# A change to a kernel

A Trainium2 kernel in raw Bass. Each change is traced through the code before it is run; then its result is given, and at the end why.

## The inputs

From the reference program:

~~~python
kernel_name = 'mk_prb_d1_jaxref_r8_40f429'
~~~

The reference program's inputs, by name, type and shape:

~~~text
L0_attn_x: float32 [4, 512, 128]
L0_attn_Wq: float32 [128, 128]
L0_attn_bq: float32 [128]
L0_attn_Wk: float32 [128, 128]
L0_attn_bk: float32 [128]
L0_attn_Wv: float32 [128, 128]
L0_attn_bv: float32 [128]
L0_attn_Wo: float32 [128, 128]
L0_attn_bo: float32 [128]
L0_ffn_w_ln1: float32 [128]
L0_ffn_w_ln2: float32 [128]
L0_ffn_W_kvd: float32 [128, 32]
L0_ffn_W_qd: float32 [128, 32]
L0_ffn_W_ku: float32 [32, 64]
L0_ffn_W_qu: float32 [32, 64]
L0_ffn_W_vu: float32 [32, 128]
L0_ffn_W_ropeq: float32 [32, 64]
L0_ffn_W_ropek: float32 [128, 64]
L0_ffn_W_o: float32 [128, 128]
L0_ffn_Wg_s: float32 [128, 128]
L0_ffn_Wu_s: float32 [128, 128]
L0_ffn_Wd_s: float32 [128, 128]
L0_ffn_Wg_r: float32 [7, 128, 128]
L0_ffn_Wu_r: float32 [7, 128, 128]
L0_ffn_Wd_r: float32 [7, 128, 128]
L0_ffn_W_router: float32 [128, 7]
L0_ffn_routing_bias: float32 [7]
~~~

## The kernel

This version passes the check below. Parts that the changes do not touch are left out, as marked.

~~~python
from contextlib import ExitStack
import numpy as np
import concourse.bass as bass
from concourse import mybir
F32 = mybir.dt.float32
BF16 = mybir.dt.bfloat16
U32 = mybir.dt.uint32
ALU = mybir.AluOpType
ACT = mybir.ActivationFunctionType
AX = mybir.AxisListType
P = 128
B = 4
S = 512
D = 128
H = 16
HD = 8
HH = HD // 2
LAT = D // 4
NT = S // P
TILES = B * NT
CHUNK = 16
DIL = 3
PAIR = 2 * CHUNK
LPH = -(-S // DIL)
LPH_PAIRS = -(-LPH // PAIR)
SX = LPH_PAIRS * PAIR * DIL
ER = 7
NE = ER + 1
LN_EPS = 1e-5
RMS_EPS = 1e-5
SCALE = float(HD) ** -0.5
NEG = -1e30
TERMS = 6
STORES = (((0, 3, 0), (3, 2, 0), (5, 1, 0)),
          ((0, 3, 0), (3, 2, 1), (5, 1, 2)))
SLOT = 64
SHIFT_ROW = TERMS * HD
P_RING = 2
def columns(widths):
    at, found = 0, {}
    for name, width in widths:
        found[name] = slice(at, at + width)
        at += width
    return found, at
WIDE, WIDE_END = columns([(n, D) for n in ("Wq", "Wk", "Wv", "Wo")] + [("W_ropek", H * HH), ("W_o", D), ("W_router", ER)]
                         + [(n, 1) for n in ("bq", "bk", "bv", "w_ln1", "w_ln2")])
LATS, LAT_END = columns([("W_kvd", D), ("W_qd", D), ("W_ku", H * HH), ("W_qu", H * HH), ("W_ropeq", H * HH),
                         ("W_vu", D)])
BANKS = {"A": 2, "B": 3, "M": 2}
GROUPS = [[("local", g * PAIR, 1) for g in range(S // PAIR)],
          [("dilated", r + DIL * PAIR * g, DIL) for r in range(DIL) for g in range(LPH_PAIRS)]]
LTILES = [gs[n:n + 4] for gs in GROUPS for n in range(0, len(gs), 4)]
NLT = len(LTILES)
def score_units():
    units = []
    for i in range(NT):
        n = S // ((i + 1) * P)
        units += [(i, list(range(h, min(h + n, H)))) for h in range(0, H, n)]
    return units
UNITS = score_units()
def exp_units(g, j):
    n = max(1, 512 // (S - j * P))
    return [list(range(h, h + n)) for h in range(4 * g, 4 * g + 4, n)]
def merged(*parts):
    keyed = [(lo + (hi - lo) * (k + 0.5) / len(one), n, k, step)
             for n, (one, lo, hi) in enumerate(parts) for k, step in enumerate(one)]
    return [x[3] for x in sorted(keyed, key=lambda x: x[:3])]
def plan():
    def project(b):
        return [("LN", b), ("XT", b, 0), ("LK", b), ("LQ", b), ("XT", b, 1), ("MA", b, 0), ("MB", b, 0),
                ("MA", b, 1), ("MB", b, 1)]
    def maxima(b):
        return [("S", b, u) for u in range(len(UNITS))] + [("SHIFT", b)]
    def latent(b):
        steps, late = [], []
        for g in range(H // 4):
            for j in range(NT):
                units = [("E", b, g, j, u) for u in range(len(exp_units(g, j)))]
                steps += units[:1] + late + units[1:]
                late = [("PV", b, g, j)]
        return steps + late
    def residual(b):
        return [("Y", b, i) for i in range(NT)] + [("YT", b), ("X1", b), ("R2", b), ("R3", b), ("X2T", b), ("ROUTE", b),
                                                  ("PICK", b)]
    def local(b):
        stages = ["LV", "LS", "LR", "LO", "LY", "LT"]
        steps = []
        for k in range(NLT + len(stages) - 1):
            for s in reversed(range(len(stages))):
                if 0 <= k - s < NLT:
                    steps.append((stages[s], b, k - s))
        return steps + [("LW", b)]
    def experts(batches):
        moe = [(c, e) for c in batches for e in range(NE)]
        steps = []
        for n in range(len(moe) + 2):
            if n < len(moe):
                steps.append(("GU",) + moe[n])
            if 1 <= n <= len(moe):
                steps.append(("DOWN",) + moe[n - 1])
            if n >= 2:
                steps.append(("ADD",) + moe[n - 2])
        return steps
    first = project(0)
    steps = first[:4] + [("KD", 0), ("WF",)] + first[4:] + [("STATS", 0), ("ST", 0), ("MV", 0)]
    steps += merged((maxima(0), 0.22, 0.88), (local(0), 0, 0.95), ([("STATS", 1)] + project(1), 0.3, 0.6),
                    ([("KD", 1)], 0.83, 0.83))
    for b in range(B - 1):
        window = [([("ST", b + 1), ("MV", b + 1)], 0, 0.06), (latent(b), 0, 1), (maxima(b + 1), 0.3, 0.92), (local(b + 1), 0.02, 0.8)]
        if b:
            window.append((residual(b - 1), 0.02, 0.5))
        if b + 2 < B:
            window.append((project(b + 2), 0.4, 0.75))
            window.append(([("KD", b + 2)], 0.68, 0.68))
        else:
# ... lines 116 to 120 left out
def bank_uses(step):
    kind = step[0]
    if kind in ("S", "LS", "DOWN"):
        return [("A", step)]
    if kind == "E":
        return [("B", step)]
    if kind == "GU":
        return [("B", step + (m,)) for m in range(2)]
    if kind in ("WF", "XT", "LQ", "LK", "MA", "MB", "MV", "SHIFT", "Y", "YT", "X1", "LV", "LO", "LY", "LT", "LW",
                "X2T", "ROUTE"):
        return [("M", step)]
    return []
class Ring:
    def __init__(self, steps, name):
        uses = [use for step in steps for ring, use in bank_uses(step) if ring == name]
        self.bank = {use: n % BANKS[name] for n, use in enumerate(uses)}
        self.count = {use: n // BANKS[name] + 1 for n, use in enumerate(uses)}
def numbers(steps, kinds):
    return {s: n + 1 for n, s in enumerate([s for s in steps if s[0] in kinds])}
def as_bf16(a):
    bits = np.ascontiguousarray(a, np.float32).view(np.uint32).astype(np.uint64)
    return ((bits + 0x7FFF + ((bits >> 16) & 1)) >> 16).astype(np.uint16)
def constants():
# ... lines 144 to 146 left out
    row_chunk = (np.arange(P)[:, None] // CHUNK) % 2
    col_chunk = (np.arange(H * PAIR)[None, :] // CHUNK) % 2
    pair = np.where(row_chunk != col_chunk, NEG, 0.0).astype(np.float32)
    inv = 1.0 / np.float32(10000.0) ** (np.arange(0, HH, 2, dtype=np.float32) / np.float32(HH))
# ... lines 151 to 156 left out
    return {
        "c_eye": eye,
        "c_masks": as_bf16(np.concatenate([eye, causal, causal.T, pair], axis=1)),
        "c_rope": np.stack([np.tile(np.repeat(t, H // 2, axis=0), (2, 1)) for t in (cosT, sinT)], axis=1),
        "c_rows": as_bf16(np.repeat([[1.0], [1.0], [0.0], [0.0]], H // 2 * S, axis=1)),
        "c_experts": np.broadcast_to(np.arange(8, dtype=np.float32), (P, 8)).copy(),
    }
def build(nc, io, out):
    steps = plan()
    rings = {name: Ring(steps, name) for name in BANKS}
    where = {use: (ring, rings[ring].bank[use], rings[ring].count[use])
             for step in steps for ring, use in bank_uses(step)}
    ls_no, lo_no = numbers(steps, {"LS"}), numbers(steps, {"LO"})
    pv_no = numbers(steps, {"PV"})
    gu_no, add_no = numbers(steps, {"GU"}), numbers(steps, {"ADD"})
    downs = [step for step in steps if step[0] == "DOWN"]
    with ExitStack() as ctx:
        def sb(name, shape, dt=F32):
            return ctx.enter_context(nc.sbuf_tensor(name, shape, dt))
        def psum(name, shape):
            return ctx.enter_context(nc.psum_tensor(name, shape, F32))
        def sem(name):
            return ctx.enter_context(nc.semaphore(name))
# ... lines 180 to 194 left out
        w_up_lat = lat[:, 2 * D:]
        w_mla = sb("w_mla", [P, 2, 2, 2, HD, H // 2])
        w_mla_v = sb("w_mla_v", [P, D])
        on_all = sb("on_all", [P, D + ER])
# ... lines 199 to 204 left out
        xrT = sb("xrT", [P, B, S])
        x2T = xrT
        stats = sb("stats", [P, TILES, 6])
        mv = sb("mv", [P, TILES, 2])
        nrm = sb("nrm", [P, 8, TILES])
        half = sb("half", [P, 2, TILES])
        qT = sb("qT", [P, 2, SX])
        kT = sb("kT", [P, SX])
        k_diag = sb("k_diag", [P, H, SX])
        v_tile = sb("v_tile", [P, 2, H, HD])
        v_loc = sb("v_loc", [P, 2, 4, H, HD + 1])
        p_loc = sb("p_loc", [P, 2, 512])
        pT_loc = sb("pT_loc", [P, 2, 512])
        row_max = sb("row_max", [P, H])
        oT_loc = sb("oT_loc", [P, 512])
        y_loc = sb("y_loc", [P, D])
        rden = sb("rden", [P, H])
        attnT = sb("attnT", [P, SX])
        rot = sb("rot", [P, 2, S])
        turned = sb("turned", [P, S])
        parts = sb("parts", [P, 2, 3, S], BF16)
        rest = sb("rest", [P, S])
        k_stack = [sb(f"k_stack{i}", [P, H // 2, S], BF16) for i in range(2)]
        q_stack = [sb(f"q_stack{i}", [P, H // 2, 2, S], BF16) for i in range(2)]
        neg_max = sb("neg_max", [P, 2, H // 2, NT])
        shift = sb("shift", [H * NT, 2, P], BF16)
        v_mla = sb("v_mla", [P, 2, NT, H, HD + 1])
        p_mla = sb("p_mla", [P, P_RING, 4, S])
        oT_mla = sb("oT_mla", [P, 4, S])
# ... lines 234 to 245 left out
        parts_dram = nc.dram_tensor("parts_dram", [B, 2, 2, TERMS, HD * H // 2, S], BF16, kind="Internal").ap()
        shift_dram = nc.dram_tensor("shift_dram", [B, 2, H * NT, P], BF16, kind="Internal").ap()
# ... lines 248 to 252 left out
        experts_in = sem("experts_in")
        k_ones_in = [sem(f"k_ones_in{i}") for i in range(2)]
        k_diag_in = sem("k_diag_in")
        parts_out = sem("parts_out")
        stacks_in = sem("stacks_in")
        shift_out = sem("shift_out")
        shift_in = sem("shift_in")
        out_done = sem("out_done")
        set_up = sem("set_up")
        zeroed = sem("zeroed")
        diag_zeroed = sem("diag_zeroed")
        xn_ready = sem("xn_ready")
        x2_ready = sem("x2_ready")
        sqrt_in, sqrt_out = sem("sqrt_in"), sem("sqrt_out")
        full = {name: [sem(f"full_{name}{i}") for i in range(n)] for name, n in BANKS.items()}
        drained = {name: [sem(f"drained_{name}{i}") for i in range(n)] for name, n in BANKS.items()}
        pv_done, c_drained = sem("pv_done"), sem("c_drained")
        v_spread = sem("v_spread")
        loc_exp = sem("loc_exp")
        loc_turned = sem("loc_turned")
        rot_ready = sem("rot_ready")
        rounded, rest_ready = sem("rounded"), sem("rest_ready")
        split_ready = sem("split_ready")
        gate_ready = sem("gate_ready")
        hid_ready = sem("hid_ready")
        added = sem("added")
        logits_ready, logits_exp = sem("logits_ready"), sem("logits_exp")
        tails_ready = sem("tails_ready")
        sum_ready = sem("sum_ready")
        v_step, g_step, s_step = sem("v_step"), sem("g_step"), sem("s_step")
        def tokens(first, step, n=PAIR):
            return slice(first, first + step * (n - 1) + 1, step)
        def runs(tile):
            found = []
            for n, (_, first, step) in enumerate(tile):
                if found and found[-1][2] + found[-1][1] * PAIR * step == first:
                    found[-1][1] += 1
                else:
                    found.append([n, 1, first, step])
            return found
        def bank_of(use):
            ring, i, _ = where[use]
            return banks[ring][i]
        def wait_full(eng, use):
            ring, i, n = where[use]
            eng.wait_ge(full[ring][i], n)
        def wait_drained(eng, use):
            ring, i, n = where[use]
            eng.wait_ge(drained[ring][i], n)
        def wait_free(eng, use):
            ring, i, n = where[use]
            if n > 1:
                eng.wait_ge(drained[ring][i], n - 1)
        def full_by(ins, use):
            ins.then_inc(full[where[use][0]][where[use][1]], 1)
        def drained_by(ins, use):
            ins.then_inc(drained[where[use][0]][where[use][1]], 1)
        E_PER_B = NT * (H // 4)
        STACK_IN = 16 * 6
        ACT_CLEARS = 12
        block = ctx.enter_context(nc.Block())
        @block.sync
        def _(sp):
            xv = io["x"].rearrange("b (i p) d -> p b i d", p=P)
            def load_x(b):
                sp.dma_start(x[:, b * NT:(b + 1) * NT, :], xv[:, b]).then_inc(x_in[b], 16)
# ... lines 319 to 328 left out
            for step in steps:
                kind, b = step[0], step[1] if len(step) > 1 else 0
                if kind == "KD":
# ... lines 332 to 335 left out
                    else:
                        wait_full(sp, ("LS", b - 1, NLT - 1))
                    for h in range(H):
                        rows = slice(HD * h, HD * h + HD)
                        sp.dma_start(k_diag[rows, h, :], kT[rows, :]).then_inc(k_diag_in, 16)
                if kind == "MB":
                    side = step[2]
                    sp.wait_ge(split_ready, 2 * b + side + 1)
                    for hp in range(2):
                        for t0, nt, part in STORES[side]:
# ... lines 346 to 349 left out
                            sp.dma_start(parts_dram[b, side, hp, t0:t0 + nt].rearrange("t p n -> p t n"),
                                         src).then_inc(parts_out, 16)
                if kind == "ST" and b < 2:
                    sp.wait_ge(zeroed, b + 1)
# ... lines 354 to 357 left out
                if kind == "ST":
                    sp.wait_ge(parts_out, 16 * 6 * 2 * (b + 1))
                    if b >= 2:
                        wait_full(sp, ("E", b - 2, H // 4 - 1, NT - 1, 0))
# ... lines 362 to 379 left out
                if kind == "WX":
                    wait_full(sp, ("LS", B - 1, NLT - 1))
                    for n, name in enumerate(("Wg", "Wu", "Wd")):
                        sp.dma_start(w_exp[:, 0, n, :], io[name + "_s"]).then_inc(experts_in, 16)
                        sp.dma_start(w_exp[:, 1:, n, :], io[name + "_r"].rearrange("e p i -> p e i")).then_inc(experts_in, 16)
                if kind == "ADD" and step[2] == NE - 1:
                    sp.wait_ge(added, add_no[step])
                    sp.dma_start(out.rearrange("b (i p) d -> p b i d", p=P)[:, b],
                                 x[:, b * NT:(b + 1) * NT, :]).then_inc(out_done, 16)
            sp.wait_ge(out_done, 16 * B)
        @block.gpsimd
        def _(pool):
            own = [0]
            def link(ins):
                own[0] += 1
                ins.then_inc(g_step, 1)
                pool.wait_ge(g_step, own[0])
            def root(n, batches, rows=2):
                c = slice(batches[0] * NT, (batches[-1] + 1) * NT)
                pool.wait_ge(sqrt_in, n)
                nc.gpsimd.tensor_tensor(nrm[:, 6:6 + rows, c], nrm[:, 4:4 + rows, c], half[:, 0:rows, c],
                                        ALU.pow).then_inc(sqrt_out, 1)
                pool.wait_ge(sqrt_out, n)
            link(nc.gpsimd.memset(half[:], 0.5))
            link(nc.gpsimd.memset(k_diag[:, ACT_CLEARS:, :], 0.0))
            pool.sem_inc(diag_zeroed, 1)
            root(1, range(1))
            def clear(i):
                nc.gpsimd.memset(k_stack[i][:].bitcast(F32), 0.0)
                nc.gpsimd.memset(q_stack[i][:].bitcast(F32), 0.0).then_inc(zeroed, 1)
                pool.wait_ge(zeroed, i + 1)
            clear(0)
            for step in steps:
                if step == ("STATS", 0):
                    root(2, range(1, B))
                if step[0] == "LV":
                    _, b, l = step
                    t = NLT * b + l
                    wait_drained(pool, step)
                    if t == 0:
                        pool.wait_ge(set_up, 3)
                    if t >= 2:
                        wait_full(pool, ("LO", (t - 2) // NLT, (t - 2) % NLT))
                    for j in range(len(LTILES[l])):
                        rows = slice(PAIR * j, PAIR * j + PAIR)
                        link(nc.gpsimd.tensor_copy(v_loc[rows, t % 2, j, :, 0:HD], v_tile[rows, t % 2, :, :]))
                    pool.sem_inc(v_spread, 1)
                if step[0] == "R2":
                    root(step[1] + 3, [step[1]], 1)
                if step == ("MB", 1, 0):
                    clear(1)
                if step[0] == "MB" and step[1] > 0:
                    _, b, side = step
                    n = 2 * b + side + 1
                    pool.wait_ge(rot_ready, n)
                    pool.wait_ge(split_ready, n - 1)
                    pool.wait_ge(parts_out, 16 * 6 * (n - 2))
                    whole = rot[:, side, :]
                    hi, mid, lo = (parts[:, side, t, :] for t in range(3))
                    link(nc.gpsimd.tensor_copy(hi, whole))
                    link(nc.gpsimd.tensor_tensor(rest[:], whole, hi, ALU.subtract))
                    link(nc.gpsimd.tensor_copy(mid, rest[:]))
                    nc.gpsimd.tensor_tensor(lo, rest[:], mid, ALU.subtract).then_inc(split_ready, 1)
                    pool.wait_ge(split_ready, n)
        @block.scalar
        def _(act):
            nc.scalar.memzero(k_diag[:, 0:ACT_CLEARS, :]).then_inc(diag_zeroed, 1)
            act.wait_ge(wide_in, 16)
            def drain(use, dst, src, bias=None, scale=None):
                wait_full(act, use)
                if bias is None and scale is None:
                    ins = nc.scalar.copy(dst, src)
                elif bias is None:
                    ins = nc.scalar.activation(dst, src, ACT.Copy, scale=scale)
                else:
                    ins = nc.scalar.activation(dst, src, ACT.Identity, bias=bias)
                drained_by(ins, use)
            for step in steps:
                kind, b = step[0], step[1] if len(step) > 1 else 0
# ... lines 459 to 462 left out
                elif kind == "LQ":
                    if b >= 2:
                        wait_full(act, ("LS", b - 2, NLT - 1))
                    drain(step, qT[:, b % 2, 0:S], bank[:], bias=cols[:, 0:1])
                elif kind == "LK":
                    if b:
                        act.wait_ge(k_diag_in, 16 * H * b)
                    drain(step, kT[:, 0:S], bank[:], bias=cols[:, 1:2])
                elif kind == "MV":
                    if b >= 2:
                        act.wait_ge(pv_done, E_PER_B * (b - 1))
                    if b < 2:
                        act.wait_ge(set_up, 3)
                    drain(step, v_mla[:, b % 2, :, :, 0:HD], bank[:].rearrange("p (i h d) -> p i h d", i=NT, h=H))
                elif kind == "MB" and b == 0:
                    side = step[2]
                    act.wait_ge(rot_ready, side + 1)
                    nc.scalar.copy(parts[:, side, 0, :], rot[:, side, :]).then_inc(rounded, 1)
                    act.wait_ge(rest_ready, side + 1)
                    nc.scalar.copy(parts[:, side, 1, :], rest[:]).then_inc(rounded, 1)
                elif kind == "YT":
                    drain(step, yT_mla, bank[:])
                elif kind == "LV":
                    t = NLT * b + step[2]
                    if t >= 2:
                        act.wait_ge(v_spread, t - 1)
                    np_ = PAIR * len(LTILES[step[2]])
                    drain(step, v_tile[0:np_, t % 2, :, :], bank[0:np_, 0:D].rearrange("p (h d) -> p h d", h=H))
                elif kind == "LS":
                    t = NLT * b + step[2]
                    np_ = PAIR * len(LTILES[step[2]])
                    wait_drained(act, step)
                    nc.scalar.activation(p_loc[0:np_, t % 2, :], p_loc[0:np_, t % 2, :], ACT.Exp,
                                         scale=SCALE).then_inc(loc_exp, 1)
                elif kind == "LO":
                    drain(step, oT_loc[:], bank[:])
                elif kind == "X2T":
                    drain(step, x2T[:, b, :], bank[:], scale=cols[:, 4:5])
                elif kind == "E":
                    _, b, g, j, u = step
                    n, w = pv_no[("PV", b, g, j)], S - j * P
                    heads = exp_units(g, j)[u]
                    if n > P_RING and u == 0:
                        act.wait_ge(pv_done, n - P_RING)
                    wait_full(act, step)
                    src = bank[:, 0:w * len(heads)].rearrange("p (h q) -> p h q", q=w)
                    m = heads[0] - 4 * g
                    drained_by(nc.scalar.activation(p_mla[:, n % P_RING, m:m + len(heads), j * P:], src,
                                                    ACT.Exp, scale=SCALE), step)
                elif kind == "PV" and step[3] == NT - 1:
                    _, b, g, _ = step
                    act.wait_ge(pv_done, pv_no[step])
                    if b and g == 0:
                        wait_full(act, ("X1", b - 1))
                    nc.scalar.copy(oT_mla[:, g, :], bank_c[:]).then_inc(c_drained, 1)
                elif kind == "ROUTE":
                    act.wait_ge(logits_ready, b + 1)
                    nc.scalar.activation(rt[:, 1, :, 0:ER], rt[:, 0, :, 0:ER], ACT.Exp, scale=-1.0).then_inc(logits_exp, 1)
                elif kind == "GU":
                    n = gu_no[step]
                    wait_full(act, step + (0,))
                    if n > 2:
                        act.wait_ge(hid_ready, n - 2)
                    nc.scalar.activation(gate[n % 2], bank_of(step + (0,))[:], ACT.Tanh, scale=0.5).then_inc(gate_ready, 1)
        @block.vector
        def _(dve):
            own = [0]
            def link(ins):
                own[0] += 1
                ins.then_inc(v_step, 1)
                dve.wait_ge(v_step, own[0])
# ... lines 534 to 547 left out
            def end_statistics(batches, n):
                c = slice(batches[0] * NT, (batches[-1] + 1) * NT)
                dve.wait_ge(sqrt_out, n)
                link(nc.vector.reciprocal(nrm[:, 2, c], nrm[:, 6, c]))
                link(nc.vector.tensor_scalar(nrm[:, 1, c], nrm[:, 7, c], RMS_EPS, None, ALU.add))
                link(nc.vector.reciprocal(nrm[:, 3, c], nrm[:, 1, c]))
            link(nc.vector.memset(nrm[:, 4:6, :], 1.0))
            begin_statistics(range(1))
            for bank in banks["M"]:
                nc.vector.memset(bank[:], 0.0)
            nc.vector.memset(bank_c[:], 0.0)
            nc.vector.memset(xnT[:, :, S:], 0.0)
            nc.vector.memset(attnT[:, S:], 0.0).then_inc(set_up, 1)
            for n in range(2):
                link(nc.vector.memset(v_loc[:, n, :, :, :], 0.0))
                for j in range(4):
                    last = nc.vector.memset(v_loc[PAIR * j:PAIR * j + PAIR, n, j, :, HD:], 1.0)
            last.then_inc(set_up, 1)
            nc.vector.memset(v_mla[:, :, :, :, HD:], 1.0).then_inc(set_up, 1)
            dve.wait_ge(set_up, 3)
            end_statistics(range(1), 1)
            def outputs(step, dst, np_, den):
                o = bank_of(step)[0:np_, :].rearrange("p (h r) -> p h r", h=H)
                wait_full(dve, step)
                kind, b, i = step
                if i or b:
                    last = ((NLT if kind == "LY" else NT) - 1) if not i else i - 1
                    wait_drained(dve, (kind, b if i else b - 1, last))
                link(nc.vector.reciprocal(den[0:np_, :], o[:, :, HD]))
                drained_by(nc.vector.tensor_tensor(dst.rearrange("p (h d) -> p h d", h=H), o[:, :, 0:HD],
                                                   den[0:np_, :].unsqueeze(2).broadcast_to((np_, H, HD)), ALU.mult), step)
            for step in steps:
                kind, b = step[0], step[1] if len(step) > 1 else 0
                bank = bank_of(step) if step in where else None
                tb = slice(b * NT, (b + 1) * NT)
                if step == ("LK", 0):
                    dve.wait_ge(wide_in, 16)
# ... lines 585 to 592 left out
                elif kind == "WF":
# ... lines 594 to 598 left out
                    for e in range(2):
                        for side, plain, turn in ((0, ku, rk), (1, qu, rq)):
# ... lines 601 to 603 left out
                            nc.vector.tensor_copy(w_mla[:, side, 1, e, HH + part:], turn[:, e, 0:part])
                    drained_by(nc.vector.tensor_copy(w_mla_v[:], bank[:, 192:192 + D]), step)
                elif kind == "LN":
                    for t in range(b * NT, b * NT + NT):
                        last = nc.vector.tensor_scalar(xn[:, t, :], x[:, t, :], mv[:, t, 0:1], nrm[:, 2, t:t + 1],
                                                       ALU.subtract, ALU.mult)
                    last.then_inc(xn_ready, 1)
                    dve.wait_ge(xn_ready, 2 * b + 1)
                    for t in range(b * NT, b * NT + NT):
                        last = nc.vector.tensor_scalar(xr[:, t, :], xn[:, t, :], nrm[:, 3, t:t + 1], None, ALU.mult)
                    last.then_inc(xn_ready, 1)
                elif kind in ("MA", "MB"):
                    side, which = step[2], int(kind == "MB")
                    if b and which == 0:
                        dve.wait_ge(split_ready, 2 * (b - 1) + side + 1)
                    if which and 2 * b + side:
                        dve.wait_ge(rot_ready, 2 * b + side)
                    dve.wait_ge(rope_in, 16)
                    wait_full(dve, step)
                    dst = turned[:] if which else rot[:, side, :]
                    drained_by(nc.vector.tensor_tensor(dst, bank[:], rope[:, which, :], ALU.mult), step)
                    if which:
                        wait_drained(dve, step)
                        nc.vector.tensor_tensor(rot[:, side, :], rot[:, side, :], turned[:], ALU.add).then_inc(rot_ready, 1)
                    if which and b == 0:
                        if side:
                            dve.wait_ge(split_ready, side)
# ... lines 631 to 637 left out
                elif kind == "S":
# ... lines 639 to 642 left out
                    if len(heads) == 1:
                        dst = neg_max[:, heads[0] % 2, heads[0] // 2, i:i + 1]
                    else:
                        a0, na = heads[0] // 2, len(heads) // 2
                        dst = neg_max[:, :, a0:a0 + na, i].rearrange("p e a -> p a e")
                        src = src.rearrange("p (a e) k -> p a e k", e=2)
                    drained_by(nc.vector.tensor_reduce(dst, src, AX.X, ALU.max, negate=True), step)
                elif kind == "SHIFT":
                    wait_full(dve, step)
                    if b:
                        dve.wait_ge(shift_out, 16 * b)
                    link(nc.vector.tensor_copy(shift[:, 0, :], bank[0:H * NT, 0:P]))
                    drained_by(nc.vector.tensor_tensor(shift[:, 1, :], bank[0:H * NT, 0:P], shift[:, 0, :],
                                                       ALU.subtract), step)
                elif kind == "LS":
                    t = NLT * b + step[2]
                    np_ = PAIR * len(LTILES[step[2]])
                    sc = bank[0:np_, :].rearrange("p (h k) -> p h k", h=H)
                    wait_full(dve, step)
                    link(nc.vector.tensor_reduce(row_max[0:np_, :], sc, AX.X, ALU.max))
                    drained_by(nc.vector.tensor_tensor(p_loc[0:np_, t % 2, :].rearrange("p (h k) -> p h k", h=H), sc,
                                                       row_max[0:np_, :].unsqueeze(2).broadcast_to((np_, H, PAIR)),
                                                       ALU.subtract), step)
                elif kind == "LR":
                    t = NLT * b + step[2]
                    np_ = PAIR * len(LTILES[step[2]])
                    dve.wait_ge(loc_exp, ls_no[("LS", b, step[2])])
                    if t >= 2:
                        wait_full(dve, ("LO", (t - 2) // NLT, (t - 2) % NLT))
                    nc.vector.transpose(pT_loc[0:np_, t % 2, :], p_loc[0:np_, t % 2, :]).then_inc(loc_turned, 1)
                elif kind == "LY":
                    np_ = PAIR * len(LTILES[step[2]])
                    outputs(step, y_loc[0:np_, :], np_, rden)
                elif kind == "LT":
                    tile = LTILES[step[2]]
                    wait_full(dve, step)
                    if b and step[2] == 0:
                        wait_full(dve, ("LW", b - 1))
                    for n, (g0, ng, first, stp) in enumerate(runs(tile)):
                        dst = attnT[:, tokens(first, stp, PAIR * ng)]
                        src = bank[:, g0 * PAIR:(g0 + ng) * PAIR]
                        if tile[0][0] == "local":
                            last = nc.vector.tensor_scalar(dst, src, cols[:, 2:3], None, ALU.add)
                        else:
                            if step[2] == S // P and n == 0:
                                wait_drained(dve, ("LT", b, S // P - 1))
                            last = nc.vector.scalar_tensor_tensor(out=dst, in0=src, scalar=cols[:, 2:3], in1=dst,
                                                                  op0=ALU.add, op1=ALU.add)
                    drained_by(last, step)
                elif kind == "LW":
                    dve.wait_ge(late_in, 16 * 2)
# ... lines 694 to 779 left out
        def _(pe):
            pe.wait_ge(set_up, 3)
            pe.wait_ge(eye_in, 16)
            for step in steps:
# ... lines 784 to 811 left out
                    full_by(nc.tensor.matmul(bank[:], w_mla[:, step[2], int(kind == "MB")].rearrange("p e d a -> p (e d a)"), xrT[:, b, :], start=True,
                                             stop=True), step)
# ... lines 814 to 866 left out
                elif kind == "YT":
                    wait_drained(pe, ("Y", b, NT - 1))
                    for i in range(NT):
                        last = nc.tensor.transpose(bank[:, i * P:(i + 1) * P], y_mla[:, i, :], eye[:])
                    full_by(last, step)
                elif kind == "X1":
                    wait_drained(pe, ("YT", b))
                    for i in range(NT):
                        last = nc.tensor.matmul(bank[:, i * D:(i + 1) * D], yT_mla[:, i * P:(i + 1) * P], w_mla_o,
                                                start=True, stop=True)
                    full_by(last, step)
                elif kind == "LV":
                    for j, (_, first, stp) in enumerate(LTILES[step[2]]):
                        last = nc.tensor.matmul(bank[PAIR * j:PAIR * j + PAIR, 0:D], xnT[:, b % 2, tokens(first, stp)],
                                                w_attn[:, 2, :], start=True, stop=True, skip_group_check=True)
                    full_by(last, step)
                elif kind == "LS":
                    if step[2] == 0:
                        pe.wait_ge(k_diag_in, 16 * H * (b + 1))
                        wait_drained(pe, ("LQ", b))
                        if b == 0:
                            pe.wait_ge(masks_in, 16)
                            pe.wait_ge(tails_ready, 1)
                    t = NLT * b + step[2]
                    if t >= 2:
                        pe.wait_ge(loc_turned, t - 1)
                    np_ = PAIR * len(LTILES[step[2]])
                    nc.tensor.matmul(bank[0:np_, :], eye16[:, 0:np_], pair16, start=True, stop=False, skip_group_check=True)
                    for j, (_, first, stp) in enumerate(LTILES[step[2]]):
                        last = nc.tensor.matmul(bank[PAIR * j:PAIR * j + PAIR, :], qT[:, b % 2, tokens(first, stp)],
                                                k_diag[:, :, tokens(first, stp)], start=False, stop=True,
                                                skip_group_check=True)
                    full_by(last, step)
                elif kind == "LO":
                    t = NLT * b + step[2]
                    np_ = PAIR * len(LTILES[step[2]])
                    pe.wait_ge(loc_turned, lo_no[step])
                    pe.wait_ge(v_spread, t + 1)
                    for h in range(0, H, 4):
                        for j in range(len(LTILES[step[2]])):
                            for m in range(4):
                                c = h * PAIR + j * PAIR
                                last = nc.tensor.matmul(bank[32 * m:32 * m + HD + 1, c:c + PAIR],
                                                        v_loc[0:np_, t % 2, j, h + m, :],
                                                        pT_loc[0:np_, t % 2, (h + m) * PAIR:(h + m + 1) * PAIR],
                                                        start=True, stop=True, skip_group_check=True)
                    full_by(last, step)
                elif kind == "LY":
                    np_ = PAIR * len(LTILES[step[2]])
                    wait_drained(pe, ("LO", b, step[2]))
                    for g in range(4):
                        last = nc.tensor.transpose(bank[0:np_, g * P:(g + 1) * P], oT_loc[:, g * P:g * P + np_], eye[:])
                    full_by(last, step)
                elif kind == "LT":
                    np_ = PAIR * len(LTILES[step[2]])
                    wait_drained(pe, ("LY", b, step[2]))
                    full_by(nc.tensor.transpose(bank[:, 0:np_], y_loc[0:np_, :], eye[0:np_, 0:np_]), step)
                elif kind == "LW":
                    wait_drained(pe, ("LT", b, NLT - 1))
                    for i in range(NT):
                        last = nc.tensor.matmul(bank[:, i * D:(i + 1) * D], attnT[:, i * P:(i + 1) * P], w_attn[:, 3, :],
                                                start=True, stop=True)
                    full_by(last, step)
                elif kind == "ROUTE":
                    wait_drained(pe, ("X2T", b))
                    for i in range(NT):
                        last = nc.tensor.matmul(bank[:, i * ER:(i + 1) * ER], x2T[:, b, i * P:(i + 1) * P],
                                                w_router, start=True, stop=True)
                    full_by(last, step)
# ... lines 936 to 952 left out
_TURNED = ("Wq", "Wk", "Wv", "Wo", "W_kvd", "W_qd")
_NAMES = ["L0_attn_" + n for n in ("x", "Wq", "bq", "Wk", "bk", "Wv", "bv", "Wo", "bo")] + ["L0_ffn_" + n for n in (
    "w_ln1", "w_ln2", "W_kvd", "W_qd", "W_ku", "W_qu", "W_vu", "W_ropeq", "W_ropek", "W_o", "Wg_s", "Wu_s", "Wd_s",
    "Wg_r", "Wu_r", "Wd_r", "W_router", "routing_bias")]
def kernel(**inputs):
# ... lines 958 to 972 left out
    for name, a in laid.items():
        arrays[f"in_{name}"] = a
        io[name] = nc.dram_tensor(f"in_{name}", a.shape, _mybir.dt.from_np(a.dtype), kind="ExternalInput").ap()
    out = nc.dram_tensor("out_0", (B, S, D), _mybir.dt.float32, kind="ExternalOutput").ap()
# ... lines 977 to 980 left out
~~~

## The check

Each version is built for the chip and then run in the instruction-level simulator with its race detector on. The run must end, and the outputs must be finite and agree with the reference within bounds. A version can fail by a data race, a semaphore race, a deadlock, NaN or inf, wrong values, a read of memory that it has not written, or a refusal by the build. The simulator fills memory that was never written with NaN and refuses most reads of bytes that still belong to an earlier tile.

## Change 1, to the kernel above

~~~diff
--- before.py
+++ after.py
@@ -83,12 +83,10 @@
         return [("Y", b, i) for i in range(NT)] + [("YT", b), ("X1", b), ("R2", b), ("R3", b), ("X2T", b), ("ROUTE", b),
                                                   ("PICK", b)]
     def local(b):
-        stages = ["LV", "LS", "LR", "LO", "LY", "LT"]
+        stages = [("LT", 4), ("LY", 3), ("LO", 2), ("LR", 1), ("LV", 1), ("LS", 0)]
         steps = []
-        for k in range(NLT + len(stages) - 1):
-            for s in reversed(range(len(stages))):
-                if 0 <= k - s < NLT:
-                    steps.append((stages[s], b, k - s))
+        for k in range(NLT + 4):
+            steps += [(stage, b, k - later) for stage, later in stages if 0 <= k - later < NLT]
         return steps + [("LW", b)]
     def experts(batches):
         moe = [(c, e) for c in batches for e in range(NE)]
@@ -166,7 +164,6 @@
     rings = {name: Ring(steps, name) for name in BANKS}
     where = {use: (ring, rings[ring].bank[use], rings[ring].count[use])
              for step in steps for ring, use in bank_uses(step)}
-    ls_no, lo_no = numbers(steps, {"LS"}), numbers(steps, {"LO"})
     pv_no = numbers(steps, {"PV"})
     gu_no, add_no = numbers(steps, {"GU"}), numbers(steps, {"ADD"})
     downs = [step for step in steps if step[0] == "DOWN"]
@@ -211,17 +208,18 @@
         qT = sb("qT", [P, 2, SX])
         kT = sb("kT", [P, SX])
         k_diag = sb("k_diag", [P, H, SX])
-        v_tile = sb("v_tile", [P, 2, H, HD])
-        v_loc = sb("v_loc", [P, 2, 4, H, HD + 1])
-        p_loc = sb("p_loc", [P, 2, 512])
-        pT_loc = sb("pT_loc", [P, 2, 512])
+        v_loc = sb("v_loc", [P, 2, H, HD + 1])
+        scratch = sb("scratch", [P, 512])
+        s_loc = scratch
+        sT_loc = sb("sT_loc", [P, 2, 512])
+        pT_loc = sb("pT_loc", [P, H, P])
         row_max = sb("row_max", [P, H])
         oT_loc = sb("oT_loc", [P, 512])
         y_loc = sb("y_loc", [P, D])
         rden = sb("rden", [P, H])
         attnT = sb("attnT", [P, SX])
         rot = sb("rot", [P, 2, S])
-        turned = sb("turned", [P, S])
+        turned = scratch
         parts = sb("parts", [P, 2, 3, S], BF16)
         rest = sb("rest", [P, S])
         k_stack = [sb(f"k_stack{i}", [P, H // 2, S], BF16) for i in range(2)]
@@ -259,6 +257,7 @@
         shift_in = sem("shift_in")
         out_done = sem("out_done")
         set_up = sem("set_up")
+        pT_cleared = sem("pT_cleared")
         zeroed = sem("zeroed")
         diag_zeroed = sem("diag_zeroed")
         xn_ready = sem("xn_ready")
@@ -267,9 +266,8 @@
         full = {name: [sem(f"full_{name}{i}") for i in range(n)] for name, n in BANKS.items()}
         drained = {name: [sem(f"drained_{name}{i}") for i in range(n)] for name, n in BANKS.items()}
         pv_done, c_drained = sem("pv_done"), sem("c_drained")
-        v_spread = sem("v_spread")
+        loc_turned = sem("loc_turned")
         loc_exp = sem("loc_exp")
-        loc_turned = sem("loc_turned")
         rot_ready = sem("rot_ready")
         rounded, rest_ready = sem("rounded"), sem("rest_ready")
         split_ready = sem("split_ready")
@@ -404,6 +402,8 @@
             link(nc.gpsimd.memset(k_diag[:, ACT_CLEARS:, :], 0.0))
             pool.sem_inc(diag_zeroed, 1)
             root(1, range(1))
+            nc.gpsimd.memset(pT_loc[:], 0.0).then_inc(pT_cleared, 1)
+            pool.wait_ge(pT_cleared, 1)
             def clear(i):
                 nc.gpsimd.memset(k_stack[i][:].bitcast(F32), 0.0)
                 nc.gpsimd.memset(q_stack[i][:].bitcast(F32), 0.0).then_inc(zeroed, 1)
@@ -412,18 +412,6 @@
             for step in steps:
                 if step == ("STATS", 0):
                     root(2, range(1, B))
-                if step[0] == "LV":
-                    _, b, l = step
-                    t = NLT * b + l
-                    wait_drained(pool, step)
-                    if t == 0:
-                        pool.wait_ge(set_up, 3)
-                    if t >= 2:
-                        wait_full(pool, ("LO", (t - 2) // NLT, (t - 2) % NLT))
-                    for j in range(len(LTILES[l])):
-                        rows = slice(PAIR * j, PAIR * j + PAIR)
-                        link(nc.gpsimd.tensor_copy(v_loc[rows, t % 2, j, :, 0:HD], v_tile[rows, t % 2, :, :]))
-                    pool.sem_inc(v_spread, 1)
                 if step[0] == "R2":
                     root(step[1] + 3, [step[1]], 1)
                 if step == ("MB", 1, 0):
@@ -433,7 +421,8 @@
                     n = 2 * b + side + 1
                     pool.wait_ge(rot_ready, n)
                     pool.wait_ge(split_ready, n - 1)
-                    pool.wait_ge(parts_out, 16 * 6 * (n - 2))
+                    if side == 0:
+                        pool.wait_ge(parts_out, 16 * 6 * 2 * b)
                     whole = rot[:, side, :]
                     hi, mid, lo = (parts[:, side, t, :] for t in range(3))
                     link(nc.gpsimd.tensor_copy(hi, whole))
@@ -484,16 +473,24 @@
                     drain(step, yT_mla, bank[:])
                 elif kind == "LV":
                     t = NLT * b + step[2]
-                    if t >= 2:
-                        act.wait_ge(v_spread, t - 1)
+                    if t < 2:
+                        act.wait_ge(set_up, 3)
+                    else:
+                        wait_full(act, ("LO", (t - 2) // NLT, (t - 2) % NLT))
                     np_ = PAIR * len(LTILES[step[2]])
-                    drain(step, v_tile[0:np_, t % 2, :, :], bank[0:np_, 0:D].rearrange("p (h d) -> p h d", h=H))
-                elif kind == "LS":
+                    drain(step, v_loc[0:np_, t % 2, :, 0:HD], bank[0:np_, 0:D].rearrange("p (h d) -> p h d", h=H))
+                elif kind == "LR":
                     t = NLT * b + step[2]
-                    np_ = PAIR * len(LTILES[step[2]])
-                    wait_drained(act, step)
-                    nc.scalar.activation(p_loc[0:np_, t % 2, :], p_loc[0:np_, t % 2, :], ACT.Exp,
-                                         scale=SCALE).then_inc(loc_exp, 1)
+                    act.wait_ge(loc_turned, t + 1)
+                    act.wait_ge(pT_cleared, 1)
+                    if t:
+                        wait_full(act, ("LO", (t - 1) // NLT, (t - 1) % NLT))
+                    for j in range(len(LTILES[step[2]])):
+                        rows = slice(PAIR * j, PAIR * j + PAIR)
+                        last = nc.scalar.activation(pT_loc[rows, :, rows],
+                                                    sT_loc[rows, t % 2, :].rearrange("p (h k) -> p h k", h=H),
+                                                    ACT.Exp, scale=SCALE)
+                    last.then_inc(loc_exp, 1)
                 elif kind == "LO":
                     drain(step, oT_loc[:], bank[:])
                 elif kind == "X2T":
@@ -558,14 +555,14 @@
             nc.vector.memset(bank_c[:], 0.0)
             nc.vector.memset(xnT[:, :, S:], 0.0)
             nc.vector.memset(attnT[:, S:], 0.0).then_inc(set_up, 1)
-            for n in range(2):
-                link(nc.vector.memset(v_loc[:, n, :, :, :], 0.0))
-                for j in range(4):
-                    last = nc.vector.memset(v_loc[PAIR * j:PAIR * j + PAIR, n, j, :, HD:], 1.0)
-            last.then_inc(set_up, 1)
+            nc.vector.memset(v_loc[:, :, :, HD:], 1.0).then_inc(set_up, 1)
             nc.vector.memset(v_mla[:, :, :, :, HD:], 1.0).then_inc(set_up, 1)
-            dve.wait_ge(set_up, 3)
             end_statistics(range(1), 1)
+            def scratch_read(step):
+                before = [s[0] for s in steps[:steps.index(step)]]
+                for done, n in ((rot_ready, before.count("MB")), (loc_turned, before.count("LS"))):
+                    if n:
+                        dve.wait_ge(done, n)
             def outputs(step, dst, np_, den):
                 o = bank_of(step)[0:np_, :].rearrange("p (h r) -> p h r", h=H)
                 wait_full(dve, step)
@@ -616,8 +613,8 @@
                     side, which = step[2], int(kind == "MB")
                     if b and which == 0:
                         dve.wait_ge(split_ready, 2 * (b - 1) + side + 1)
-                    if which and 2 * b + side:
-                        dve.wait_ge(rot_ready, 2 * b + side)
+                    if which:
+                        scratch_read(step)
                     dve.wait_ge(rope_in, 16)
                     wait_full(dve, step)
                     dst = turned[:] if which else rot[:, side, :]
@@ -659,17 +656,15 @@
                     np_ = PAIR * len(LTILES[step[2]])
                     sc = bank[0:np_, :].rearrange("p (h k) -> p h k", h=H)
                     wait_full(dve, step)
+                    scratch_read(step)
                     link(nc.vector.tensor_reduce(row_max[0:np_, :], sc, AX.X, ALU.max))
-                    drained_by(nc.vector.tensor_tensor(p_loc[0:np_, t % 2, :].rearrange("p (h k) -> p h k", h=H), sc,
+                    drained_by(nc.vector.tensor_tensor(s_loc[0:np_, :].rearrange("p (h k) -> p h k", h=H), sc,
                                                        row_max[0:np_, :].unsqueeze(2).broadcast_to((np_, H, PAIR)),
                                                        ALU.subtract), step)
-                elif kind == "LR":
-                    t = NLT * b + step[2]
-                    np_ = PAIR * len(LTILES[step[2]])
-                    dve.wait_ge(loc_exp, ls_no[("LS", b, step[2])])
+                    wait_drained(dve, step)
                     if t >= 2:
-                        wait_full(dve, ("LO", (t - 2) // NLT, (t - 2) % NLT))
-                    nc.vector.transpose(pT_loc[0:np_, t % 2, :], p_loc[0:np_, t % 2, :]).then_inc(loc_turned, 1)
+                        dve.wait_ge(loc_exp, t - 1)
+                    nc.vector.transpose(sT_loc[0:np_, t % 2, :], s_loc[0:np_, :]).then_inc(loc_turned, 1)
                 elif kind == "LY":
                     np_ = PAIR * len(LTILES[step[2]])
                     outputs(step, y_loc[0:np_, :], np_, rden)
@@ -887,9 +882,6 @@
                         if b == 0:
                             pe.wait_ge(masks_in, 16)
                             pe.wait_ge(tails_ready, 1)
-                    t = NLT * b + step[2]
-                    if t >= 2:
-                        pe.wait_ge(loc_turned, t - 1)
                     np_ = PAIR * len(LTILES[step[2]])
                     nc.tensor.matmul(bank[0:np_, :], eye16[:, 0:np_], pair16, start=True, stop=False, skip_group_check=True)
                     for j, (_, first, stp) in enumerate(LTILES[step[2]]):
@@ -900,16 +892,12 @@
                 elif kind == "LO":
                     t = NLT * b + step[2]
                     np_ = PAIR * len(LTILES[step[2]])
-                    pe.wait_ge(loc_turned, lo_no[step])
-                    pe.wait_ge(v_spread, t + 1)
-                    for h in range(0, H, 4):
-                        for j in range(len(LTILES[step[2]])):
-                            for m in range(4):
-                                c = h * PAIR + j * PAIR
-                                last = nc.tensor.matmul(bank[32 * m:32 * m + HD + 1, c:c + PAIR],
-                                                        v_loc[0:np_, t % 2, j, h + m, :],
-                                                        pT_loc[0:np_, t % 2, (h + m) * PAIR:(h + m + 1) * PAIR],
-                                                        start=True, stop=True, skip_group_check=True)
+                    pe.wait_ge(loc_exp, t + 1)
+                    wait_drained(pe, ("LV", b, step[2]))
+                    for h in range(H):
+                        m, c = h % 4, h // 4 * P
+                        last = nc.tensor.matmul(bank[32 * m:32 * m + HD + 1, c:c + np_], v_loc[0:np_, t % 2, h, :],
+                                                pT_loc[0:np_, h, 0:np_], start=True, stop=True, skip_group_check=True)
                     full_by(last, step)
                 elif kind == "LY":
                     np_ = PAIR * len(LTILES[step[2]])
~~~

### Trace

1. The hunks in order, as facts only.
 - `local`: new stage order, k running 0..12 (NLT = 9).
 - `ls_no`, `lo_no` are removed.
 - Buffers: `v_tile`, the old `v_loc`, `p_loc`, the old `pT_loc` and `turned` go; `v_loc [P,2,H,9]`, `scratch`, `sT_loc [P,2,512]` and `pT_loc [P,H,P]` come, with `s_loc` and `turned` both naming `scratch`.
 - Semaphores: `pT_cleared` is added, `v_spread` is removed.
 - Pool: memset of `pT_loc`, LV branch removed, `parts_out` wait altered.
 - ACT: LV drains directly into `v_loc`; the LS branch becomes an LR branch.
 - DVE: set-up memsets and one wait change, `scratch_read` is added, MB and LS change, LR is removed.
 - PE: the `loc_turned` wait in LS goes; LO has one matmul per head.

2. Schedule by hand. k=0: LS0. k=1: LR0, LV0, LS1. k=2: LO0, LR1, LV1, LS2. k=4: LT0, LY1, LO2, LR3, LV3, LS4. k=12: LT8. Each printed engine loop walks `steps` in order, so a wait is harmless if its producer stands earlier in the plan.
 - LR(t) waits `wait_full(act, ("LO", (t - 1)...))`. LO(t-1) is in round t+1 ahead of LR(t).
 - LV(t) waits for LO(t-2), round t.
 - LS(t) waits `loc_exp` at t-1, raised by LR(t-2), round t-1.
 - LO(t) waits `loc_exp` at t+1 and LV(t) drained, both round t+1.
 All of them point backwards.

3. Does moving LS across LV upset KD, which sits at a fixed fraction of a window and waits for LS(b-1, 8)? The local list has 55 steps, and the rounds through k=8 hold 1+3+4+5+30 = 43, so LS8 is index 42. In the first merge that gives 0.95·42.5/55 = 0.73, below 0.83. In later windows 0.02+0.78·42.5/55 = 0.62, below 0.68. KD still follows the LS that it waits for. LV8 now comes after LS8, so something keyed to LS8 might miss LV8's read of `xnT`. The next writer of that slot is the drain of XT(b+2), one window later; PE issues that XT after LV8, and the tensor-engine page of the Trainium skill has MATMULs complete in program order. The full semaphore of that XT therefore covers LV8. What `w_exp` aliases under WX is in left-out lines.

4. Space per partition. Gone: 1024+4608+4096+4096+2048 = 15872 B. Added: 1152+2048+4096+8192 = 15488 B. Use falls by 384 B.

5. `scratch`: could an LS overwrite `turned` before the add reads it, or the reverse? Both writers and both printed readers are on DVE. The VectorE page warns that a same-engine read-after-write needs a semaphore. MB writes `turned`, does `wait_drained(dve, step)`, adds, and raises `rot_ready`. LS writes `s_loc`, does `wait_drained(dve, step)`, transposes, and raises `loc_turned`. Before either writes, `scratch_read` waits for `rot_ready` at the number of earlier MBs and `loc_turned` at the number of earlier LSs. First MB: both counts are 0, no wait. LS (0,0): `rot_ready` 2. MB (1,0), after six LSs: `loc_turned` 6. Every count is raised earlier by DVE itself, so both the hazard and a hang are excluded. Lines 631–637 are left out and the verdict does not rest on them.

6. `sT_loc`, two slots. LS0 and LS1 fill 0 and 1; LS2 waits `loc_exp` 1, which is LR0 having read slot 0. LS17 waits for 16, which is LR15. LR(t) waits `loc_turned` t+1 before reading. `loc_exp` rides on the last of up to four ACT instructions; the PSUM page calls the ScalarE queue strict FIFO, and the increment is attached to the engine instruction. Each semaphore has one raising engine.

7. `pT_loc`. Who writes the off-diagonal zeros before PE reads them? Pool clears everything with `.then_inc(pT_cleared, 1)`; ACT waits for it before its first block, and PE waits for `loc_exp`, so the order is transitive. For tile 4+4 (two groups), rows 0:64 and columns 0:64 are read, all covered. Overwriting: LR(t) waits for LO(t-1) full, so the single buffer is not changed under the matmuls. Pool's memset comes after `root(1, ...)`, which delays no earlier need.

8. Values. The DVE transpose acts on 32×32 blocks, per the VectorE page, so sT[32j+k, 32h+q] = s[32j+q, 32h+k]. ACT places this at `pT_loc[rows, h, rows]`, key on partition, query on column. LO contracts `v_loc[0:np_, t % 2, h, :]` with it: M=9, N=128 or 64, output at partition 32m, column h//4·128+32j+q. That equals the former layout `h * PAIR + j * PAIR`. Zeros keep other groups out of both the sum and the ones column. Exponentiating after the transpose commutes with it, and masked entries become 0. Whole-bank ACT drains meet bytes memset in the M banks or older finite data. Every matmul is complete in itself with `start=True, stop=True`, so clearing other bits in its bank loses nothing: the PSUM page says only bits are cleared, not data.

9. `v_loc`. For t<2 ACT waits `set_up` 3; otherwise it waits for LO(t-2) full. PE waits for LV drained, replacing the two steps through Pool. The ones column is written by DVE before `set_up` 2 and PE starts with `set_up` 3. There are still three increments: `attnT`, `v_loc`, `v_mla`. Does DVE need its removed `set_up` wait? `end_statistics` reads `nrm` rows 6 and 7 from Pool behind `sqrt_out`; padding in `attnT` is touched in LT only after PE, which waited for `set_up`. The contents of `begin_statistics` are left out.

10. `parts_out`. For b=1, side 0, Pool waits for 16·6·2 = 192: exactly all 12 stores of batch 0, so a partial count by other stores cannot satisfy it. Side 1 needs no more, since both sides were already drained. sp issues those stores at earlier MBs, so no cycle. The old side-0 value was 96, which is weaker.

11. `oT_loc` and `y_loc` keep single slots: LY(t) precedes LO(t+1) in PE order, and LT(t) precedes LY(t+1), so the full waits by ACT and DVE cover the old reads. PE's removed `loc_turned` wait guarded `p_loc`; bank A reuse rests on its drained semaphore, and the score buffer on `scratch_read`.

12. Weighing: no fault was found in the printed lines. The riskiest new access is the shared `scratch`, closed by `for done, n in ((rot_ready, before.count("MB")), (loc_turned, before.count("LS")))` with its `dve.wait_ge(done, n)`; next is single-slot `pT_loc`, closed by the LO(t-1) wait. What remains is a left-out use of a renamed buffer. The forecast is a pass.

Verdict before the run: it passes the check (chance of passing: 88 in 100).

### Result

The version passed the check.

## Why change 1 passed

A near version deadlocked:

~~~text
DeadlockException: Deadlock detected!
simulate(): machine quiescent with 6 timeline(s) still parked — deadlock:
  Core 0: PE waits for ACT, ACT waits for PE.
  Core 0: PE is stuck at I-3560 (EventSemaphore, just before kernel.py:900): drained_M0 (Sem139) is 7 and must be >= 8. ACT I-412 (TensorCopy, kernel.py:441) would add 1, but comes 1 instruction after I-411, where ACT is stuck; 103 more instructions would add to it.
  Core 0: ACT is stuck at I-411 (EventSemaphore, just before kernel.py:441): full_M0 (Sem132) is 8 and must be >= 9. PE I-3576 (Matmult, kernel.py:900) would add 1, but comes 16 instructions after I-3560, where PE is stuck; 102 more instructions would add to it.
[cut]
~~~

From that version to this one:

~~~diff
--- before.py
+++ after.py
@@ -84,10 +84,8 @@
                                                   ("PICK", b)]
     def local(b):
-        stages = ["LV", "LS", "LR", "LO", "LY", "LT"]
+        stages = [("LT", 4), ("LY", 3), ("LO", 2), ("LR", 1), ("LV", 1), ("LS", 0)]
         steps = []
-        for k in range(NLT + len(stages) - 1):
-            for s in reversed(range(len(stages))):
-                if 0 <= k - s < NLT:
-                    steps.append((stages[s], b, k - s))
+        for k in range(NLT + 4):
+            steps += [(stage, b, k - later) for stage, later in stages if 0 <= k - later < NLT]
         return steps + [("LW", b)]
     def experts(batches):
@@ -424,5 +422,6 @@
                     pool.wait_ge(rot_ready, n)
                     pool.wait_ge(split_ready, n - 1)
-                    pool.wait_ge(parts_out, 16 * 6 * (n - 2))
+                    if side == 0:
+                        pool.wait_ge(parts_out, 16 * 6 * 2 * b)
                     whole = rot[:, side, :]
                     hi, mid, lo = (parts[:, side, t, :] for t in range(3))
~~~

The easiest place to break is ACT's drain of LV, which now writes `v_loc` directly and therefore must wait for `wait_full(act, ("LO", (t - 2) // NLT, (t - 2) % NLT))`. The new stage list keeps that wait backward: LO(t-2) falls in round t, LV(t) in round t+1.

In the near version LV(t) stood in round t and LO(t-2) in round t+1. ACT then holds LV's undrained PSUM bank while waiting for an LO that comes later in the plan. The message fits: `full_M0` is 8, ACT I-411 needs 9, and that increment is I-3576, the last of sixteen LO matmuls, which follow I-3560. PE at I-3560 needs `drained_M0` 8, which ACT I-412, LV's drain, would add. So LV is use 8 of M0 and the LO it waits for is use 9, held back by `eng.wait_ge(drained[ring][i], n - 1)` in `wait_free`; PE's call of it is in left-out lines. The tile follows from the plan: ten M uses come before the local steps, so in the old order LV3 is use 8 of M0 and LO1 is use 9. LV2 also waits forward, for LO0, but LO0 is on M1 and LV2 passes: it is the use 7 that `drained_M0` counts.

In the kernel before the change, ACT waited only for the full bank and `v_spread` and drained into `v_tile`, freeing the bank; Pool held the LO wait.

The rule comes from code and message: a consumer that must free a ring bank may not first wait for a later user of that bank.

On a chip. No chip run of this version is shown, and a pass in the simulator leaves that open.

The trace in hindsight. The forecast was right. Step 2 decided it: it places LO(t-2) in round t and LV(t) after it, in round t+1, so the new ACT wait points backward. It did not spell out the M-bank cycle that the old order makes. Step 12 ranked `scratch` and `pT_loc` as riskiest, while the near run broke at the LV wait. Step 3 rested on left-out lines for the `xnT` writer and for what `w_exp` aliases, step 5 on lines 631–637 not mattering, and step 9 on `begin_statistics`; the pass settles these for the simulator only.

To carry over. When a staging buffer is removed so that the drain of a PSUM ring bank itself waits for a later stage, check that this stage precedes the drain in the issue plan, or that neither it nor any step its engine issues before it waits, directly or through another engine, for anything that the draining engine issues behind that wait, the drain of the same bank included.
